# A change to a kernel

A Trainium2 kernel in raw Bass. Each change is traced through the code before it is run; then its result is given, and at the end why.

## The inputs

From the reference program:

~~~python
kernel_name = 'mk_vit_tower_d2_tok_img1024_r4_36c0ed'
~~~

The reference program's inputs, by name, type and shape:

~~~text
x: float32 [64, 3, 84, 84]
L0_tok_pixel_masks: float32 [4, 1, 168, 168]
L0_tok_conv_w: float32 [256, 3, 14, 14]
L0_tok_class_emb: float32 [256]
L0_tok_la_ln_q_g: float32 [256]
L0_tok_la_ln_q_b: float32 [256]
L0_tok_la_wq: float32 [256, 256]
L0_tok_la_ln_kv_g: float32 [256]
L0_tok_la_ln_kv_b: float32 [256]
L0_tok_la_wkv: float32 [256, 512]
L0_tok_la_proj_w: float32 [256, 256]
L0_tok_la_proj_b: float32 [256]
L0_tok_ga_ln_q_g: float32 [256]
L0_tok_ga_ln_q_b: float32 [256]
L0_tok_ga_wq: float32 [256, 256]
L0_tok_ga_ln_kv_g: float32 [256]
L0_tok_ga_ln_kv_b: float32 [256]
L0_tok_ga_wkv: float32 [256, 512]
L0_tok_ga_proj_w: float32 [256, 256]
L0_tok_ga_proj_b: float32 [256]
L0_tok_mod_w: float32 [256, 256]
L0_tok_mod_b: float32 [256]
L0_attn_w_attn: float32 [768, 256]
L0_attn_w_proj: float32 [256, 256]
L0_ffn_router: float32 [256, 8]
L0_ffn_experts_gate: float32 [8, 256, 128]
L0_ffn_experts_up: float32 [8, 256, 128]
L0_ffn_experts_down: float32 [8, 128, 256]
L0_ffn_shared_gate: float32 [256, 256]
L0_ffn_shared_up: float32 [256, 256]
L0_ffn_shared_down: float32 [256, 256]
L1_attn_Wq: float32 [256, 256]
L1_attn_Wk: float32 [256, 256]
L1_attn_Wv: float32 [256, 256]
L1_attn_Wo: float32 [256, 256]
L1_ffn_w_gate: float32 [1024, 256]
L1_ffn_w_up: float32 [1024, 256]
L1_ffn_w_down: float32 [256, 1024]
~~~

## The kernel

This version passes the check below. Parts that the changes do not touch are left out, as marked.

~~~python
from contextlib import ExitStack
import numpy as np
import concourse.bass as bass
from concourse import mybir
F32 = mybir.dt.float32
BF16 = mybir.dt.bfloat16
ALU = mybir.AluOpType
ACT = mybir.ActivationFunctionType
AX = mybir.AxisListType
P = 128
C = 256
KC = C // P
NB = 64
T = 5
NTOK = NB * T
CONV_K = 3 * 14 * 14
CK = 5
CP = 120
NPATCH = 9
X_LOADS = [0, 1, 3, 6, 9, 12, 15, 18]
NT = 2 * NPATCH
LH, LD = 8, 32
HH = 8
HD = 16
E = 8
NM = E + 2
INNER = 1024
NI = INNER // P
EPS = 1e-5
MAGIC = 12582912.0
BLK = [0, 2, 1, 3, 4]
ROWS = [P, P, NB]
NEG = -3.0e38
C_ID, C_FOLD, C_IDX, C_COS, C_SIN, C_END = 0, 128, 192, 200, 264, 328
W_Q, W_KV, W_P, W_M, W_GQ, W_GKV, W_GP, W_END = 0, 256, 768, 1024, 1280, 1536, 2048, 2304
R_LAP, R_GAP, R_MOD, R_CLS = range(4)
G_LQ, G_LKV, G_GQ, G_GKV = 0, 2, 4, 6
# ... lines 38 to 62 left out
LN_ORDER = ([("tile", i) for i in range(9)] + [("q", 0)] + [("tile", i) for i in range(9, 14)] + [("cls", 0)]
            + [("tile", i) for i in range(14, 18)] + [("q", 1), ("lo", 0), ("at0", 0), ("lo", 1), ("at0", 1)]
            + [("moe", 0), ("moe", 1), ("at0", 2), ("moe", 2)] + [(n, j) for n in ("at1", "ffn") for j in range(3)])
LN = {k: i for i, k in enumerate(LN_ORDER)}
NLN = len(LN_ORDER)
TRUNK_NORMS = ("at0", "moe", "at1", "ffn")
XN = {k: i for i, k in enumerate(k for k in LN_ORDER if k[0] in TRUNK_NORMS)}
POOL_INTS = 1
NAB = 2 * P
MOE_ORDER = [8, 9] + list(range(E))
FIRST_QKV = (0, 2, 1, 3, 4)
XT_BANK = {"at0": (0, 0, 0), "moe": (0, 1, 2), "at1": (0, 1, 3)}
QKV_BANK = [(3, 7, 2, 6, 2), (6, 7, 0, 1, 2)]
YT_BANK = [(0, 1, 2), (4, 5, 4)]
AO_BANK = [(7, 6, 2), (6, 7, 5)]
def vit_tower(nc, xk, cw, cst, sel_in, fcols, frows, tokw, at0w, at0p, router, moe_gu, moe_d,
              at1w, at1p, ffg, ffu, ffd, out):
    with ExitStack() as ctx:
        def sb(name, shape, dt=F32):
            return ctx.enter_context(nc.sbuf_tensor(name, shape, dt))
        def sem(name):
            return ctx.enter_context(nc.semaphore(name))
        def bc(ap, axis, n):
            shape = list(ap.shape)
            shape.insert(axis, n)
            return ap.unsqueeze(axis).broadcast_to(shape)
        bank = [ctx.enter_context(nc.psum_tensor(f"bank{i}", [P, 512], F32)) for i in range(8)]
# ... lines 90 to 112 left out
        kvb = sb("kvb", [P, 6 + NPATCH, C])
        hm = sb("hm", [P, 2, INNER])
        act_m = sb("act_m", [P, 2, NAB + P])
        hqT = sb("hqT", [P, NI, P], BF16)
# ... lines 117 to 127 left out
        G = sb("G", [P, KC, LH])
# ... lines 129 to 144 left out
                names = "abcd"[:len(shape)]
                dims = dict(zip(names[1:], shape[1:]))
                got.append(part.rearrange(f"p ({' '.join(names)}) -> p {' '.join(names)}", **dims))
                at += n
            assert at <= whole.shape[1]
            return got
        ffw_sb, at1w_sb, at1p_sb, dn_sb = views(
            x_sb[:, :, :].rearrange("p c n -> p (c n)"), (3, 2 * INNER), (KC, 2, 3 * P), (KC, C), (NM, C))
        qkv, aprod, y, yT = views(kvb[:, :, :].rearrange("p i n -> p (i n)"), (T, 3 * P), (T, P), (T, P), (KC, NTOK))
        th, act_a = views(lnT[:, :, :, :].rearrange("p i c n -> p (i c n)"), (2, 512), (2, 512))
        ffq_sb, xn, xT = views(pe[:, :, :].rearrange("p i n -> p (i n)"), (3, 2 * INNER, BF16), (3, C), (KC, NTOK))
        xqT, rot = views(prod[:, :, :].rearrange("p t n -> p (t n)"), (KC, NTOK, BF16), (2, 2 * HH, HD))
        gateq = ffq_sb[:, 0, :].rearrange("p (c n) -> p c n", c=KC)
        upq = ffq_sb[:, 1, :].rearrange("p (c n) -> p c n", c=KC)
        downq = ffq_sb[:, 2, :].rearrange("p (c n) -> p c n", c=NI)
        h = sb("h", [P, 3, C])
        S = sb("S", [P, T, HH, T])
        S1 = sb("S1", [P, T, HH])
        lg = sb("lg", [P, 3, E])
        rt = sb("rt", [P, 5, 3, E])
        rs = sb("rs", [P, 3, 3])
        c3 = sb("c3", [P, 2, 3, E], BF16)
        c3T = sb("c3T", [3 * E, NAB], BF16)
        cc = sb("cc", [P, E // 2])
        junk = sb("junk", [P, 2 * INNER], BF16)
        wsum = sb("wsum", [P, 5])
        wsc = sb("wsc", [P, 5])
        winv = sb("winv", [P, 5])
        wf = sb("wf", [P, 2])
        fx = sb("fx", [P, 8, 3])
        hmx = sb("hmx", [P, 3])
        stats = sb("stats", [P, NLN, 6])
        mv = sb("mv", [P, NLN, 2])
        veps = sb("veps", [P, NLN])
        rstd = sb("rstd", [P, NLN])
        nhalf = sb("nhalf", [P, 1])
        magic = sb("magic", [P, 2])
        ld_cst, ld_sel, ld_fc, ld_fr = (sem(n) for n in ("ld_cst", "ld_sel", "ld_fc", "ld_fr"))
        ld_x = [sem(f"ld_x{i}") for i in range(7)]
        ld_cw = [sem(f"ld_cw{i}") for i in range(2)]
        ld_tq, ld_tkv, ld_tp, ld_tg = (sem(n) for n in ("ld_tq", "ld_tkv", "ld_tp", "ld_tg"))
        ld_at0, ld_rt, ld_at1 = sem("ld_at0"), sem("ld_rt"), sem("ld_at1")
        ld_gu = [sem(f"ld_gu{i}") for i in range(3)]
        ld_dn = sem("ld_dn")
        ld_ff = sem("ld_ff")
        chain = sem("chain")
        pchain = sem("pchain")
        var_ready, rstd_ready = sem("var_ready"), sem("rstd_ready")
        consts_ready = sem("consts_ready")
        xh_ready = sem("xh_ready")
        norm_ready = sem("norm_ready")
        red_added = sem("red_added")
        pe_step = {k: sem("pe_" + k) for k in
                   ("conv", "T", "kv", "K", "V", "clsT", "gq", "qT", "q", "aggT", "proj", "loT", "mod",
                    "lnloT", "gv", "gs", "pT", "fold", "cls", "sumA")}
        ev = {k: sem("ev_" + k) for k in
              ("conv", "T", "kv", "clsT", "gq", "qT", "q", "aggT", "proj", "loT", "mod", "lnloT",
               "gs", "pgv", "pT", "fold", "cls", "sumA")}
        local_exp, local_arg = sem("local_exp"), sem("local_arg")
        scored = sem("scored")
        agg_ready = sem("agg_ready")
        g_ready = sem("g_ready")
        gexp, garg = sem("gexp"), sem("garg")
        gp_ready = sem("gp_ready")
        abs_done = sem("abs_done")
        intA = sem("intA")
        scaledB, intB = sem("scaledB"), sem("intB")
        xn_ready = sem("xn_ready")
        xnT_done, xT_ready = sem("xnT_done"), sem("xT_ready")
        qkv_done, qkv_ready = sem("qkv_done"), sem("qkv_ready")
        at_arg, at_exp = sem("at_arg"), sem("at_exp")
        rot_ready, rot_used = sem("rot_ready"), sem("rot_used")
        probs_ready = sem("probs_ready")
        y_ready, yT_done, yT_ready, ao_done = sem("y_ready"), sem("yT_done"), sem("yT_ready"), sem("ao_done")
        h_ready = sem("h_ready")
        rt_done, rt_arg, rt_exp, c3_ready, c3T_done, c3T_ready = (
            sem(n) for n in ("rt_done", "rt_arg", "rt_exp", "c3_ready", "c3T_done", "c3T_ready"))
        coef_done = sem("coef_done")
        acc_done = sem("acc_done")
        gu_done, th_ready, gu_used, act_ready, dn_done = (
            sem(n) for n in ("gu_done", "th_ready", "gu_used", "act_ready", "dn_done"))
        cgu_done, cth_ready, chid_ready, chT_done, cact_ready, cdn_done, cc_ready = (
            sem(n) for n in ("cgu_done", "cth_ready", "chid_ready", "chT_done", "cact_ready", "cdn_done", "cc_ready"))
        scB_ready = sem("scB_ready")
        xq_ready, xqT_done, xqT_ready = sem("xq_ready"), sem("xqT_done"), sem("xqT_ready")
        hs_ready = sem("hs_ready")
        fg_done, fth_ready, fg_used = sem("fg_done"), sem("fth_ready"), sem("fg_used")
        hq_ready, hqT_done, hqT_ready, fd_done = sem("hq_ready"), sem("hqT_done"), sem("hqT_ready"), sem("fd_done")
        tscale_ready = sem("tscale_ready")
        stored = sem("stored")
        STEPS = tokenizer_steps()
        block = ctx.enter_context(nc.Block())
        @block.sync
        def _(sp):
            xmain = xk.rearrange("(c p) n -> p c n", p=CP)
            cmain = cw.rearrange("(c p) n -> p c n", p=CP)
            def load_x(g):
                cols = slice(X_LOADS[g] * P, X_LOADS[g + 1] * P)
                sp.dma_start(x_sb[0:CP, :, cols], xmain[:, :, cols]).then_inc(ld_x[g], 16)
            load_x(0)
            sp.dma_start(cw_sb[:, 0:2, :], cmain[:, 0:2, :]).then_inc(ld_cw[0], 16)
            sp.dma_start(cw_sb[:, 2:CK, :], cmain[:, 2:CK, :]).then_inc(ld_cw[1], 16)
            load_x(1)
            load_x(2)
            sp.dma_start(fc[:, :, :], fcols).then_inc(ld_fc, 16)
            sp.dma_start(cst_sb[:, :], cst).then_inc(ld_cst, 16)
            load_x(3)
            sp.dma_start(tw[:, :, W_Q:W_KV], tokw[:, :, W_Q:W_KV]).then_inc(ld_tq, 16)
            sp.dma_start(tw[:, :, W_KV:W_P], tokw[:, :, W_KV:W_P]).then_inc(ld_tkv, 16)
            load_x(4)
            sp.dma_start(at0w_sb[:, :, :, :], at0w).then_inc(ld_at0, 16)
            sp.dma_start(at0p_sb[:, :, :], at0p).then_inc(ld_at0, 16)
            load_x(5)
            sp.dma_start(fr[:, :, :], bc(frows, 0, P)).then_inc(ld_fr, 16)
            load_x(6)
            sp.dma_start(tw[:, :, W_GQ:W_END], tokw[:, :, W_GQ:W_END]).then_inc(ld_tg, 16)
            sp.dma_start(tw[:, :, W_P:W_GQ], tokw[:, :, W_P:W_GQ]).then_inc(ld_tp, 16)
            sp.dma_start(router_sb[:, :, :], router).then_inc(ld_rt, 16)
            sp.dma_start(sel[:, :, :], sel_in).then_inc(ld_sel, 16)
            sp.dma_start(gu_sb[:, 8:10], moe_gu[:, 8:10]).then_inc(ld_gu[0], 16)
            sp.dma_start(gu_sb[:, 0:4], moe_gu[:, 0:4]).then_inc(ld_gu[1], 16)
            sp.dma_start(gu_sb[:, 4:8], moe_gu[:, 4:8]).then_inc(ld_gu[2], 16)
            sp.wait_ge(pe_step["conv"], NT)
            sp.dma_start(dn_sb[:, :, :], moe_d).then_inc(ld_dn, 16)
            for i, w in enumerate((ffg, ffu, ffd)):
                sp.dma_start(ffw_sb[:, i, :], w).then_inc(ld_ff, 16)
            sp.dma_start(at1w_sb[:, :, :, :], at1w).then_inc(ld_at1, 16)
            sp.dma_start(at1p_sb[:, :, :], at1p).then_inc(ld_at1, 16)
            for s in (0, 2, 1, 3, 4):
                j, half = BLK[s] // 2, BLK[s] % 2
                sp.wait_ge(h_ready, 9 + j + 1)
                sp.dma_start(out[:, s, :], h[half * NB:(half + 1) * NB, j, :]).then_inc(stored, 16)
            sp.wait_ge(stored, 16 * T)
        @block.tensor
        def _(te):
            def mm(o, l, r, c, n):
                return te.matmul(o, l, r, start=(c == 0), stop=(c == n - 1))
            def keep_warm(b, n):
                for _ in range(n):
                    te.matmul(bank[b][:, 0:P], ones[:, :], ones[:, :], start=True, stop=True)
            def turn(o, src, np_):
                for c in range(KC):
                    last = te.transpose(o[:, c, 0:np_], src[0:np_, c * P:(c + 1) * P], ident[0:np_, 0:np_])
                return last
            def chunks(b, n=P):
                return bank[b][:, 0:KC * P].rearrange("p (c n) -> p c n", c=KC)
            def conv(i):
                if i in X_LOADS:
                    te.wait_ge(ld_x[X_LOADS.index(i)], 16)
                if i >= 2:
                    te.wait_ge(ev["conv"], i - 1)
                cols = slice(i * P, (i + 1) * P)
                for c in range(CK):
                    if i == 0 and c in (0, 2):
                        te.wait_ge(ld_cw[c // 2], 16)
                    last = mm(bank[i % 2][:, 0:C], x_sb[0:CP, c, cols], cw_sb[:, c, :], c, CK)
                last.then_inc(pe_step["conv"], 1)
            def tile_T(i):
                te.wait_ge(norm_ready, i + 1)
                if i >= 2:
                    te.wait_ge(ev["T"], i - 1)
                if i == 0:
                    te.wait_ge(ld_cst, 16)
                turn(chunks(2 + i % 2), pe[:, i, :], P).then_inc(pe_step["T"], 1)
            def key_value(u, i, c0, c1):
                if u == 0:
                    te.wait_ge(ld_tkv, 16)
                te.wait_ge(ev["T"], i + 1)
                if u >= 2:
                    te.wait_ge(ev["kv"], u - 1)
                for c in range(KC):
                    last = mm(bank[4 + u % 2][:, 0:c1 - c0], lnT[:, i % NPATCH, c, :], tw[:, c, W_KV + c0:W_KV + c1], c, KC)
                return last
            def tile_kv(i):
                key_value(i, i, 0, 2 * C).then_inc(pe_step["kv"], 1)
            def tile_k(i):
                key_value(i, i, 0, C).then_inc(pe_step["K"], 1)
            def tile_v(i):
                key_value(i + NPATCH, i, C, 2 * C).then_inc(pe_step["V"], 1)
            def cls_T(_):
                te.wait_ge(ld_cst, 16)
                te.wait_ge(xh_ready, 2)
                te.wait_ge(ev["qT"], 1)
                turn(chunks(6), xh[:, 2, :], P).then_inc(pe_step["clsT"], 1)
# ... lines 329 to 335 left out
            def q_T(w):
                te.wait_ge(xh_ready, 1 + 2 * w)
                if w:
                    te.wait_ge(ev["aggT"], 1)
                turn(chunks(6), xh[:, w, :], P).then_inc(pe_step["qT"], 1)
# ... lines 341 to 348 left out
            def sum_a(_):
                te.wait_ge(abs_done, 2)
                te.wait_ge(consts_ready, 5)
                mm(bank[7][:, 0:2], ones[:, :], wsum[:, 0:2], 0, 1).then_inc(pe_step["sumA"], 1)
            def agg_T(w):
                te.wait_ge(agg_ready, w + 1)
                te.wait_ge(ev["lnloT"] if w else ev["clsT"], 1)
                turn(chunks(6), agg[:, :], P).then_inc(pe_step["aggT"], 1)
# ... lines 357 to 364 left out
            def lo_T(w):
                te.wait_ge(ev["proj"], w + 1)
                te.wait_ge(ev["aggT"] if w else ev["qT"], 2)
                turn(chunks(6), lo[:, w, :], P).then_inc(pe_step["loT"], 1)
            def mod(w):
                te.wait_ge(ev["loT"], w + 1)
                te.wait_ge(ev["proj"] if w else ev["q"], 2)
                for c in range(KC):
                    last = mm(bank[7][:, 0:C], loT[:, c, :], tw[:, c, W_M:W_GQ], c, KC)
                last.then_inc(pe_step["mod"], 1)
            def lnlo_T(w):
                te.wait_ge(xh_ready, 4 + w)
                te.wait_ge(ev["loT"], w + 1)
                turn(chunks(6), xh[:, w, :], P).then_inc(pe_step["lnloT"], 1)
# ... lines 379 to 399 left out
            def fold_halves(_):
                te.wait_ge(ev["pgv"], 1)
                for c in range(KC):
                    for w in range(2):
                        last = mm(bank[5][:, c * NB:(c + 1) * NB], pgv[:, w, c * P:(c + 1) * P], fold, w, 2)
                last.then_inc(pe_step["fold"], 1)
            def cls_out(_):
                te.wait_ge(ev["fold"], 1)
                for c in range(KC):
                    last = mm(bank[5][0:NB, C:2 * C], gfold[:, c, :], tw[:, c, W_GP:W_END], c, KC)
                last.then_inc(pe_step["cls"], 1)
            def tokens_T(n, j):
                te.wait_ge(xn_ready, XN[n, j] + 1)
                turn(chunks(XT_BANK[n][j]), xn[:, j, :], ROWS[j]).then_inc(xnT_done, 1)
# ... lines 414 to 421 left out
            def first_T(j):
                if j == 0:
                    te.wait_ge(ev["conv"], NT)
                else:
                    te.wait_ge(xT_ready, 1 if j == 1 else XN["moe", 0] + 1)
                tokens_T("at0", j)
# ... lines 428 to 446 left out
            def project(layer, j, wp):
                te.wait_ge(yT_ready, 3 * layer + (2 if j < 2 else 3))
                for c in range(KC):
                    last = mm(bank[AO_BANK[layer][j]][0:ROWS[j], 0:C], yT[:, c, j * P:j * P + ROWS[j]],
                              wp[:, c, :], c, KC)
                last.then_inc(ao_done, 1)
# ... lines 453 to 479 left out
            def coef_T():
                te.wait_ge(c3_ready, 1)
                bankb = bank[3][0:3 * E, 0:P].bitcast(BF16)
                for j in range(2):
                    last = te.transpose(bankb[:, j * P:(j + 1) * P], c3[:, j, :, :].rearrange("p a e -> p (a e)"), identb[:, :])
                last.then_inc(c3T_done, 1)
# ... lines 486 to 533 left out
            def class_T(q):
                te.wait_ge(chid_ready, q + 1)
                te.transpose(bank[4 + q % 2][:, 2 * P:3 * P], act_a[:, q % 2, NAB:NAB + P], ident).then_inc(chT_done, 1)
# ... lines 537 to 544 left out
            tokens_T("moe", 1)
            gate_up(0)
            route_logits(0)
            first_T(2)
            gate_up(1)
            first_qkv(4)
            gate_up(2)
            down(0)
            gate_up(3)
            down(1)
            te.wait_ge(ld_sel, 16)
            te.wait_ge(consts_ready, 5)
            coef_T()
            coef_rows(2)
            for i in range(4, NM):
                gate_up(i)
                if i == 6:
                    project(0, 2, at0p_sb)
                if i == 8:
                    route_logits(1)
                coef_rows(i - 1)
                down(i - 2)
                if i == 5:
                    y_T(0, 2)
                if i == 7:
                    tokens_T("moe", 2)
            class_gate_up(0)
            coef_rows(NM - 1)
            down(NM - 2)
            class_gate_up(1)
            down(NM - 1)
            class_T(0)
            class_T(1)
            class_down(0)
            class_gate_up(2)
            class_down(1)
            class_gate_up(3)
            te.wait_ge(ld_at1, 32)
            te.wait_ge(h_ready, 4)
            tokens_T("at1", 0)
            class_T(2)
            te.wait_ge(h_ready, 5)
            tokens_T("at1", 1)
            class_T(3)
            token_qkv(1, 0, at1w_sb)
            token_qkv(1, 1, at1w_sb)
            class_down(2)
            class_gate_up(4)
            class_down(3)
            token_qkv(1, 2, at1w_sb)
            class_T(4)
            token_qkv(1, 3, at1w_sb)
            class_down(4)
            keep_warm(3, 18)
            te.wait_ge(at_arg, 3)
            keep_warm(3, 2)
            tokens_T("at1", 2)
            token_qkv(1, 4, at1w_sb)
            keep_warm(3, 3)
            y_T(1, 0)
            keep_warm(3, 4)
            y_T(1, 1)
            project(1, 0, at1p_sb)
            project(1, 1, at1p_sb)
            keep_warm(3, 6)
            te.wait_ge(h_ready, 8)
            keep_warm(3, 10)
            def grid_T(j):
                te.wait_ge(xq_ready, j + 1)
                if j == 2:
                    te.wait_ge(xqT_ready, 2)
                turn(chunks(min(6 + j, 7)), xn[:, j, :], ROWS[j]).then_inc(xqT_done, 1)
            def ff_up(k):
                j, half = k // 2, k % 2
                te.wait_ge(xqT_ready, j + 1)
                if k >= 2:
                    te.wait_ge(fg_used, k - 1)
                for gu, wq in enumerate((gateq, upq)):
                    for c in range(KC):
                        last = mm(bank[2 * gu + k % 2][0:ROWS[j], :], xqT[:, c, j * P:j * P + ROWS[j]],
                                  wq[:, c, half * 512:(half + 1) * 512], c, KC)
                last.then_inc(fg_done, 1)
            def ff_down(j):
                r = ROWS[j]
                for half in range(2):
                    te.wait_ge(hs_ready, 2 * j + half + 1)
                    if j == 0 and half:
                        te.wait_ge(h_ready, 9)
                    if j:
                        te.wait_ge(hqT_ready, 2 * j - 1 + half)
                    for c in range(NI // 2):
                        k = half * NI // 2 + c
                        last = te.transpose(bank[4 + half][:, c * P:c * P + r], hm[0:r, j % 2, k * P:(k + 1) * P],
                                            ident[0:r, 0:r])
                    last.then_inc(hqT_done, 1)
                if j == 1:
                    te.wait_ge(xqT_ready, 3)
                if j == 2:
                    te.wait_ge(h_ready, 10)
                for c in range(NI):
                    if c % (NI // 2) == 0:
                        te.wait_ge(hqT_ready, 2 * j + 1 + c // (NI // 2))
                    last = mm(bank[6 + j % 2][0:r, 0:C], hqT[:, c, 0:r], downq[:, c, :], c, NI)
                last.then_inc(fd_done, 1)
            te.wait_ge(intB, 6)
            grid_T(0)
            ff_up(0)
            ff_up(1)
            grid_T(1)
            y_T(1, 2)
            project(1, 2, at1p_sb)
            ff_up(2)
            ff_up(3)
            ff_down(0)
            grid_T(2)
            ff_up(4)
            ff_up(5)
            ff_down(1)
            ff_down(2)
        @block.scalar
        def _(ac):
            def copy(o, i):
                return ac.activation(o, i, ACT.Copy)
            def chunks(b):
                return bank[b][:, 0:KC * P].rearrange("p (c n) -> p c n", c=KC)
            def affine(o, b, g):
                for c in range(KC):
                    last = ac.activation(o(c), chunks(b)[:, c, :], ACT.Identity,
                                         bias=fc[:, g + 1, c:c + 1], scale=fc[:, g, c:c + 1])
                return last
            def conv(i):
                ac.wait_ge(pe_step["conv"], i + 1)
                copy(pe[:, i, :], bank[i % 2][:, 0:C]).then_inc(ev["conv"], 1)
            def tile_T(i):
                ac.wait_ge(pe_step["T"], i + 1)
                if i == 0:
                    ac.wait_ge(ld_fc, 16)
                if i >= NPATCH:
                    ac.wait_ge(pe_step["kv"], i - NPATCH + 1)
                affine(lambda c: lnT[:, i % NPATCH, c, :], 2 + i % 2, G_LKV).then_inc(ev["T"], 1)
            def tile_kv(i):
                ac.wait_ge(pe_step["kv"], i + 1)
                if i >= 6:
                    ac.wait_ge(scored, i // 3 - 1)
                k, v = i % 6, 6 + i
                copy(kvb[:, k:v + 1:v - k, :], bank[4 + i % 2][:, :].rearrange("p (a n) -> p a n", a=2)
                     ).then_inc(ev["kv"], 1)
            def tile_k(i):
                ac.wait_ge(pe_step["K"], i - NPATCH + 1)
                ac.wait_ge(scored, i // 3 - 1)
                copy(kvb[:, i % 6, :], bank[4 + i % 2][:, 0:C]).then_inc(ev["kv"], 1)
            def tile_v(i):
                ac.wait_ge(pe_step["V"], i - NPATCH + 1)
                ac.wait_ge(agg_ready, 1)
                copy(kvb[:, 6 + i - NPATCH, :], bank[4 + (i + NPATCH) % 2][:, 0:C]).then_inc(ev["kv"], 1)
            def cls_T(_):
                ac.wait_ge(pe_step["clsT"], 1)
                affine(lambda c: clsT[:, c, :], 6, G_GQ).then_inc(ev["clsT"], 1)
            def cls_q(_):
                ac.wait_ge(pe_step["gq"], 1)
                copy(gq[:, :], bank[7][:, 0:C]).then_inc(ev["gq"], 1)
            def q_T(w):
                if w == 0:
                    ac.wait_ge(ld_fc, 16)
                ac.wait_ge(pe_step["qT"], w + 1)
                if w:
                    ac.wait_ge(pe_step["q"], w)
                affine(lambda c: qlnT[:, c, :], 6, G_LQ).then_inc(ev["qT"], 1)
            def q_mm(w):
                ac.wait_ge(pe_step["q"], w + 1)
                ac.activation(q_sb[:, w, :], bank[7][:, 0:C], ACT.Copy, scale=float(C) ** -0.5).then_inc(ev["q"], 1)
            def exp_local(w):
                ac.wait_ge(local_arg, w + 1)
                ac.activation(sc[:, :, :], sc[:, :, :], ACT.Exp).then_inc(local_exp, 1)
            def agg_T(w):
                ac.wait_ge(pe_step["aggT"], w + 1)
                copy(aggT[:, :, :], chunks(6)).then_inc(ev["aggT"], 1)
            def lo_T(w):
                ac.wait_ge(pe_step["loT"], w + 1)
                copy(loT[:, :, :], chunks(6)).then_inc(ev["loT"], 1)
            def lnlo_T(w):
                ac.wait_ge(pe_step["lnloT"], w + 1)
                affine(lambda c: lnloT[:, c, w, :], 6, G_GKV).then_inc(ev["lnloT"], 1)
            def abs_sums(lots, first):
                for n, (i, src) in enumerate(lots):
                    if first + n:
                        ac.wait_ge(abs_done, first + n)
                    ac.activation(junk[:, 0:src.shape[1]], src, ACT.Abs, accum_out=wsum[:, i:i + 1]).then_inc(abs_done, 1)
            def abs_b(k):
                ac.wait_ge(ld_ff, 48)
                abs_sums([(2 + k, ffw_sb[:, k, :])], 2 + k)
            def abs_a(_):
                ac.wait_ge(ld_at0, 32)
                abs_sums([(0, at0w_flat), (1, at0p_flat)], 0)
            def exp_global(_):
                ac.wait_ge(garg, 1)
                ac.activation(gsc[:, :, :], gsc[:, :, :], ACT.Exp, scale=float(C) ** -0.5).then_inc(gexp, 1)
            def fold_halves(_):
                ac.wait_ge(pe_step["fold"], 1)
                copy(gfold[:, :, :], bank[5][:, 0:KC * NB].rearrange("p (c n) -> p c n", c=KC)).then_inc(ev["fold"], 1)
            def tokens_T(n, j):
                ac.wait_ge(xnT_done, XN[n, j] + 1)
                r = ROWS[j]
                copy(xT[:, :, j * P:j * P + r], chunks(XT_BANK[n][j])[:, :, 0:r]).then_inc(xT_ready, 1)
            def token_qkv(layer, n, s):
                ac.wait_ge(qkv_done, T * layer + n + 1)
                copy(qkv[:, s, :], bank[QKV_BANK[layer][s]][:, 0:3 * P]).then_inc(qkv_ready, 1)
            def exp_scores(layer, k):
                part = S[:, 0:4, :, :] if k == 0 else S[:, 4, :, :]
                ac.wait_ge(at_arg, 2 * layer + k + 1)
                ac.activation(part, part, ACT.Exp, scale=wf[:, 0:1] if layer == 0 else HD ** -0.5).then_inc(at_exp, 1)
# ... lines 756 to 775 left out
            def route_exp(part):
                t = ((0, 2), (2, 3))[part]
                ac.wait_ge(rt_arg, part + 1)
                ac.activation(lg[:, t[0]:t[1], :], lg[:, t[0]:t[1], :], ACT.Exp).then_inc(rt_exp, 1)
            def coef_T():
                ac.wait_ge(c3T_done, 1)
                copy(c3T[:, :], bank[3][0:3 * E, 0:P].bitcast(BF16)).then_inc(c3T_ready, 1)
            def gate_tanh(i):
                ac.wait_ge(gu_done, i + 1)
                if i >= 2:
                    ac.wait_ge(gu_used, i - 1)
                ac.activation(th[:, i % 2, 0:NAB], bank[4 + i % 2][:, 0:NAB], ACT.Tanh, scale=0.5).then_inc(th_ready, 1)
            def class_tanh(q):
                ac.wait_ge(cgu_done, q + 1)
                ac.activation(th[:, q % 2, NAB:NAB + P], bank[4 + q % 2][:, 0:P], ACT.Tanh, scale=0.5
                              ).then_inc(cth_ready, 1)
            def class_T(q):
                ac.wait_ge(chT_done, q + 1)
                if q >= 2:
                    ac.wait_ge(cdn_done, q - 1)
                copy(act_m[:, q % 2, NAB:NAB + P], bank[4 + q % 2][:, 2 * P:3 * P]).then_inc(cact_ready, 1)
# ... lines 797 to 799 left out
            gate_tanh(1)
            token_qkv(0, 4, 4)
            abs_b(2)
            gate_tanh(2)
            gate_tanh(3)
            coef_T()
            exp_scores(0, 1)
            for i in range(4, NM):
                gate_tanh(i)
                if i == 8:
                    route_exp(1)
                if i == 4:
                    ac.wait_ge(scB_ready, 1)
                k, part = (i - 4) // 2, slice((i % 2) * INNER, (i % 2 + 1) * INNER)
                ac.activation(ffw_sb[:, k, part], ffw_sb[:, k, part], ACT.Copy,
                              scale=winv[:, 2 + k:3 + k]).then_inc(scaledB, 1)
                if i == 5:
                    y_T(0, 2)
                if i == 7:
                    tokens_T("moe", 2)
            class_tanh(0)
            class_tanh(1)
            class_T(0)
            class_T(1)
            class_tanh(2)
            class_tanh(3)
            tokens_T("at1", 0)
            class_T(2)
            tokens_T("at1", 1)
            class_T(3)
            token_qkv(1, 0, 0)
            token_qkv(1, 1, 1)
            class_tanh(4)
            token_qkv(1, 2, 2)
            class_T(4)
            token_qkv(1, 3, 3)
            exp_scores(1, 0)
            tokens_T("at1", 2)
            token_qkv(1, 4, 4)
            y_T(1, 0)
            y_T(1, 1)
            exp_scores(1, 1)
            ac.activation(junk[:, 0:1], magic[:, 0:1], ACT.Silu).then_inc(abs_done, 1)
            def grid_T(j):
                ac.wait_ge(xqT_done, j + 1)
                ac.activation(xqT[:, :, j * P:j * P + ROWS[j]], chunks(min(6 + j, 7))[:, :, 0:ROWS[j]], ACT.Identity,
                              bias=magic[:, 1:2]).then_inc(xqT_ready, 1)
            def ff_tanh(k):
                j = k // 2
                ac.wait_ge(fg_done, k + 1)
                ac.wait_ge(tscale_ready, j + 1)
                if k >= 2:
                    ac.wait_ge(fg_used, k - 1)
                r = ROWS[j]
                ac.activation(th[0:r, k % 2, :], bank[k % 2][0:r, :], ACT.Silu,
                              scale=fx[0:r, 3, j:j + 1]).then_inc(fth_ready, 1)
            def ff_grid(j):
                r = ROWS[j]
                ac.wait_ge(hq_ready, j + 1)
                for half in range(2):
                    o = hm[0:r, j % 2, half * 512:(half + 1) * 512]
                    ac.activation(o, o, ACT.Identity, bias=magic[0:r, 0:1], scale=fx[0:r, 6, j:j + 1]).then_inc(hs_ready, 1)
            def ff_T(j):
                r = ROWS[j]
                for half in range(2):
                    ac.wait_ge(hqT_done, 2 * j + half + 1)
                    if j:
                        ac.wait_ge(fd_done, j)
                    ac.activation(hqT[:, half * NI // 2:(half + 1) * NI // 2, 0:r],
                                  bank[4 + half][:, :].rearrange("p (c n) -> p c n", c=NI // 2)[:, :, 0:r],
                                  ACT.Identity, bias=magic[:, 1:2]).then_inc(hqT_ready, 1)
            grid_T(0)
            ff_tanh(0)
            ff_tanh(1)
            grid_T(1)
            y_T(1, 2)
            ff_tanh(2)
            ff_grid(0)
            ff_tanh(3)
            ff_T(0)
            grid_T(2)
            ff_tanh(4)
            ff_tanh(5)
            ff_grid(1)
            ff_T(1)
            ff_grid(2)
            ff_T(2)
        @block.gpsimd
        def _(po):
            links = [0]
            def link(ins):
                links[0] += 1
                ins.then_inc(pchain, 1)
                po.wait_ge(pchain, links[0])
            po.memset(nhalf[:, :], -0.5).then_inc(consts_ready, 1)
            po.memset(ones[:, :], 1.0).then_inc(consts_ready, 1)
            po.memset(magic[:, 0:1], MAGIC).then_inc(consts_ready, 1)
            po.memset(magic[:, 1:2], -MAGIC).then_inc(consts_ready, 1)
            po.memset(S[:, :, :, :], NEG).then_inc(consts_ready, 1)
            po.wait_ge(consts_ready, 5)
            def root(key):
                r = ROWS[key[1]] if key[0] in ("at0", "moe", "at1", "ffn") else P
                i = LN[key]
                po.wait_ge(var_ready, i + 1)
                link(po.tensor_scalar(veps[0:r, i:i + 1], mv[0:r, i, 1:2], EPS, None, ALU.add))
                po.tensor_tensor(rstd[0:r, i:i + 1], veps[0:r, i:i + 1], nhalf[0:r, :], ALU.pow).then_inc(rstd_ready, 1)
            def add_patch(i):
                w, t = i // NPATCH, i % NPATCH
                if t == 0:
                    return
                po.wait_ge(ev["conv"], i + 1)
                if t > 1:
                    po.wait_ge(red_added, 8 * w + t - 1)
                po.tensor_tensor(red[:, w, :], pe[:, i, :], pe[:, i - 1, :] if t == 1 else red[:, w, :],
                                 ALU.add).then_inc(red_added, 1)
            def class_values(layer):
                po.wait_ge(probs_ready, layer + 1)
                v = qkv[:, :, 2 * P:3 * P].rearrange("p s (h d) -> p s h d", d=HD)
                pr = bc(S[:, T - 1, :, :].rearrange("p h s -> p s h"), 3, HD)
                link(po.tensor_tensor(aprod[:, :, :].rearrange("p s (h d) -> p s h d", d=HD), v, pr, ALU.mult))
                for s in range(1, T):
                    last = po.tensor_tensor(y[:, T - 1, :], aprod[:, 0, :] if s == 1 else y[:, T - 1, :], aprod[:, s, :],
                                            ALU.add)
                    if s < T - 1:
                        link(last)
                last.then_inc(y_ready, 1)
            for key in LN_ORDER:
                if key == ("at1", 0):
                    break
                if key == ("moe", 2):
                    class_values(0)
                if key[0] == "tile" and key[1] < NT - 2:
                    add_patch(key[1])
                if key in (("tile", NT - 3), ("tile", NT - 2)):
                    add_patch(key[1] + 1)
                root(key)
            for u in range(POOL_INTS):
                k, part = u // 2, slice((u % 2) * INNER, (u % 2 + 1) * INNER)
                po.wait_ge(scaledB, u + 1)
                w = ffw_sb[:, k, part]
                link(po.tensor_scalar(w, w, MAGIC, MAGIC + 1.0, ALU.add, ALU.min))
                po.tensor_scalar(ffq_sb[:, k, part], w, MAGIC - 1.0, MAGIC, ALU.max, ALU.subtract).then_inc(intB, 1)
            for j in range(2):
                root(("at1", j))
            def swap_halves(s):
                half = HD // 2
                v = qkv[:, s, 0:2 * P].rearrange("p (g d) -> p g d", d=HD)
                sin = cst_sb[:, C_SIN + HD * (s - 1):C_SIN + HD * s]
                if s > 2:
                    po.wait_ge(rot_used, s - 2)
                po.wait_ge(qkv_ready, T + s + 1)
                po.tensor_tensor(rot[:, s % 2, :, 0:half], v[:, :, half:HD], bc(sin[:, 0:half], 1, 2 * HH),
                                 ALU.mult).then_inc(rot_ready, 1)
                po.tensor_tensor(rot[:, s % 2, :, half:HD], v[:, :, 0:half], bc(sin[:, half:HD], 1, 2 * HH),
                                 ALU.mult).then_inc(rot_ready, 1)
            for s in range(1, T):
                if s == T - 1:
                    root(("at1", 2))
                swap_halves(s)
            for j in range(2):
                root(("ffn", j))
            class_values(1)
            root(("ffn", 2))
        @block.vector
        def _(ve):
            links = [0]
            def link(ins):
                links[0] += 1
                ins.then_inc(chain, 1)
                ve.wait_ge(chain, links[0])
            def chunks(b):
                return bank[b][:, 0:KC * P].rearrange("p (c n) -> p c n", c=KC)
            def ln_stats(key, src, r=P):
                i = LN[key]
                link(ve.bn_stats(stats[0:r, i, :], src))
                ve.bn_aggr(mv[0:r, i, :], stats[0:r, i, :]).then_inc(var_ready, 1)
            def ln_norm(key, dst, src, r=P):
                i = LN[key]
                ve.wait_ge(rstd_ready, i + 1)
                return ve.tensor_scalar(dst, src, mv[0:r, i, 0:1], rstd[0:r, i:i + 1], ALU.subtract, ALU.mult)
            def class_row():
                ve.wait_ge(ld_fr, 16)
                ln_stats(("cls", 0), fr[:, R_CLS, :])
                ve.tensor_tensor(clsb[:, :], fr[0:NB, R_CLS, :], fr[0:NB, R_GAP, :], ALU.add)
                ln_norm(("cls", 0), xh[:, 2, :], fr[:, R_CLS, :]).then_inc(xh_ready, 1)
            def stats_tile(i):
                ve.wait_ge(ev["conv"], i + 1)
                ln_stats(("tile", i), pe[:, i, :])
            def norm_tile(i):
                w, t = i // NPATCH, i % NPATCH
                ve.wait_ge(red_added, 8 * w + max(t, 1))
                ln_norm(("tile", i), pe[:, i, :], pe[:, i, :]).then_inc(norm_ready, 1)
            def query_stats(w):
                ve.wait_ge(red_added, 8 * w + 8)
                link(ve.tensor_scalar(red[:, w, :], red[:, w, :], 1.0 / NPATCH, None, ALU.mult))
                ln_stats(("q", w), red[:, w, :])
            def query_norm(w):
                ln_norm(("q", w), xh[:, w, :], red[:, w, :]).then_inc(xh_ready, 1)
            def class_query():
                ve.wait_ge(ev["gq"], 1)
                link(ve.tensor_tensor(gprod[:, :, :], tw[:, :, W_GKV:W_GKV + C], bc(gq[:, :], 1, KC), ALU.mult))
                ve.tensor_reduce(G[:, :, :], gprod[:, :, :].rearrange("p c (h d) -> p c h d", d=LD), AX.X,
                                 ALU.add).then_inc(g_ready, 1)
# ... lines 1003 to 1012 left out
            def window_softmax(w):
# ... lines 1014 to 1018 left out
                link(ve.tensor_reduce(z, by_head, AX.X, ALU.add))
                link(ve.reciprocal(z, z))
                link(ve.tensor_tensor(sc[:, :, :], sc[:, :, :], bc(z, 1, NPATCH), ALU.mult))
            def weigh(t0, t1):
                return ve.tensor_tensor(prod[:, t0:t1, :].rearrange("p t (h d) -> p t h d", d=LD),
                                        kvb[:, 6 + t0:6 + t1, :].rearrange("p t (h d) -> p t h d", d=LD),
                                        bc(sc[:, t0:t1, :], 3, LD), ALU.mult)
            def window_values_first():
                ve.tensor_reduce(agg[:, :], prod[:, 0:NPATCH, :].rearrange("p t f -> p f t"), AX.X, ALU.add
                                 ).then_inc(agg_ready, 1)
                ve.wait_ge(agg_ready, 1)
# ... lines 1030 to 1046 left out
            def local_norm(w):
                ve.wait_ge(pe_step["qT"], w + 1)
                ln_norm(("lo", w), xh[:, w, :], lo[:, w, :]).then_inc(xh_ready, 1)
            def trunk_rows(w):
                ve.wait_ge(pe_step["mod"], w + 1)
                ve.tensor_tensor(h[:, w, :], bank[7][:, 0:C], fr[:, R_MOD, :], ALU.add).then_inc(ev["mod"], 1)
                ve.wait_ge(ev["mod"], w + 1)
                ln_stats(("at0", w), h[:, w, :])
            def trunk_norm(w):
                if w == 0:
                    ve.wait_ge(pe_step["T"], NT)
                ln_norm(("at0", w), xn[:, w, :], h[:, w, :]).then_inc(xn_ready, 1)
            def scales_a():
# ... lines 1060 to 1063 left out
                link(last)
                link(ve.reciprocal(winv[:, 0:2], wsc[:, 0:2]))
                link(ve.tensor_scalar(wf[:, 0:1], wsc[:, 0:1], wsc[:, 0:1], HD ** -0.5, ALU.mult, ALU.mult))
                ve.tensor_tensor(wf[:, 1:2], wsc[:, 0:1], wsc[:, 1:2], ALU.mult).then_inc(ev["sumA"], 1)
            def clipped_integers(o, w, top):
                link(ve.tensor_scalar(w, w, MAGIC, MAGIC + top, ALU.add, ALU.min))
                return ve.tensor_scalar(o, w, MAGIC - top, MAGIC, ALU.max, ALU.subtract)
            def integers_a():
                for i, w in enumerate((at0w_flat, at0p_flat)):
                    link(ve.tensor_scalar(w, w, winv[:, i:i + 1], MAGIC, ALU.mult, ALU.add))
                    link(ve.tensor_scalar(w, w, MAGIC - 2.0, MAGIC + 2.0, ALU.max, ALU.min))
                    ve.tensor_scalar(w, w, MAGIC, None, ALU.subtract).then_inc(intA, 1)
            for i in range(NT):
                stats_tile(i)
# ... lines 1078 to 1129 left out
            def softmax_part(k):
                t0, t1 = ((0, 4), (4, 5))[k]
                return (S[:, t0:t1, :, :].rearrange("p t h s -> p (t h) s"),
                        S1[:, t0:t1, :].rearrange("p t h -> p (t h)"))
            def softmax_shift(k):
                rows, m = softmax_part(k)
                link(ve.tensor_reduce(m, rows, AX.X, ALU.max))
                ve.tensor_tensor(rows, rows, bc(m, 2, T), ALU.subtract).then_inc(at_arg, 1)
            def softmax_divide(layer, k):
                rows, m = softmax_part(k)
                ve.wait_ge(at_exp, 2 * layer + k + 1)
                link(ve.tensor_reduce(m, rows, AX.X, ALU.add))
                link(ve.reciprocal(m, m))
                return ve.tensor_tensor(rows, rows, bc(m, 2, T), ALU.mult)
            def values(layer, t):
# ... lines 1145 to 1174 left out
            for t in range(4):
                values(0, t)
            link(ve.reciprocal(gsm[:, 2, :], gsm[:, 1, :]))
            ve.tensor_tensor(gsc[:, :, :], gsc[:, :, :], bc(gsm[:, 2, :], 1, 4), ALU.mult).then_inc(gp_ready, 1)
            ve.wait_ge(pe_step["pT"], 1)
# ... lines 1180 to 1187 left out
            def expert_norm(j):
                r = ROWS[j]
                ve.wait_ge(xnT_done, XN["at0", j] + 1)
                ln_norm(("moe", j), xn[0:r, j, :], h[0:r, j, :], r).then_inc(xn_ready, 1)
            def route(part):
# ... lines 1193 to 1206 left out
                def probabilities():
                    ve.wait_ge(rt_exp, part + 1)
                    link(ve.tensor_reduce(z, lgp, AX.X, ALU.add))
                    link(ve.reciprocal(z, z))
                    link(ve.tensor_tensor(prob, lgp, bc(z, 2, E), ALU.mult))
                def choose(k):
# ... lines 1213 to 1239 left out
            def expert(i):
# ... lines 1241 to 1245 left out
                if i >= 2:
# ... lines 1247 to 1251 left out
                    if i == 2:
                        link(ve.tensor_scalar(wsc[:, 2:5], bank[3][:, 384:387], 1.0 / (C * INNER), 1e-5,
                                              ALU.mult, ALU.max))
                        ve.reciprocal(winv[:, 2:5], wsc[:, 2:5]).then_inc(scB_ready, 1)
                    ve.tensor_tensor(act_m[:, i % 2, 0:NAB], a, bank[3][:, 0:NAB], ALU.mult).then_inc(act_ready, 1)
                else:
# ... lines 1258 to 1266 left out
            def clear_scores():
                ve.wait_ge(y_ready, T)
                link(ve.memset(S[:, :, :, :], NEG))
            def integers_b(u):
                k, part = u // 2, slice((u % 2) * INNER, (u % 2 + 1) * INNER)
                ve.wait_ge(scaledB, u + 1)
                clipped_integers(ffq_sb[:, k, part], ffw_sb[:, k, part], 1.0).then_inc(intB, 1)
# ... lines 1274 to 1279 left out
            def attention_norm(j):
                r = ROWS[j]
                ln_norm(("at1", j), xn[0:r, j, :], h[0:r, j, :], r).then_inc(xn_ready, 1)
# ... lines 1283 to 1292 left out
            expert(1)
            probabilities()
            choose(0)
            choose(1)
            split()
            shift, probabilities, choose, halves = route(1)
            beside = {2: [lambda: softmax_divide(0, 1).then_inc(probs_ready, 1)],
                      5: [lambda: add_attention(0, 2)], 6: [lambda: expert_norm(2), clear_scores],
                      7: [shift], 8: [probabilities, lambda: choose(0)], 9: [lambda: choose(1), halves]}
            for i in range(2, NM):
                expert(i)
                for part in beside.get(i, []):
                    part()
            class_expert(0)
            ve.wait_ge(cc_ready, 1)
            class_expert(1)
            add_experts(0)
            add_experts(1)
            attention_norm(0)
            attention_norm(1)
            class_expert(2)
            class_expert(3)
            integers_b(1)
            integers_b(2)
            score(1, 1, 0)
            integers_b(3)
            score(1, 2, 1)
            class_expert(4)
            integers_b(4)
            integers_b(5)
            score(1, 3, 2)
            add_experts(2)
            score(1, 4, 3)
            softmax_shift(0)
            attention_norm(2)
            link(softmax_divide(1, 0))
            for t in range(4):
                values(1, t)
            score(1, 5, 4)
            softmax_shift(1)
            ve.memset(fx[:, 0, :], 1.0)
            add_attention(1, 0)
            add_attention(1, 1)
            softmax_divide(1, 1).then_inc(probs_ready, 1)
            amax, sx, unit, gscale, least, hsize, sh, fo = (fx[:, i] for i in range(8))
            def grid_tokens(j0, j1):
                cols = slice(j0, j1)
                for j in range(j0, j1):
                    r = ROWS[j]
                    ln_norm(("ffn", j), xn[0:r, j, :], h[0:r, j, :], r).then_inc(xn_ready, 1)
                for j in range(j0, j1):
                    r = ROWS[j]
                    ve.wait_ge(xn_ready, 9 + j + 1)
                    last = ve.tensor_reduce(amax[0:r, j:j + 1], xn[0:r, j, :], AX.X, ALU.max, apply_absolute_value=True)
                link(last)
                link(ve.tensor_scalar(amax[:, cols], amax[:, cols], 1.0 / 127.0, 1e-5 / 127.0, ALU.mult, ALU.max))
                link(ve.reciprocal(sx[:, cols], amax[:, cols]))
                for j in range(j0, j1):
                    r = ROWS[j]
                    ve.tensor_scalar(xn[0:r, j, :], xn[0:r, j, :], sx[0:r, j:j + 1], MAGIC, ALU.mult, ALU.add
                                     ).then_inc(xq_ready, 1)
                for j in range(j0, j1):
                    ve.tensor_scalar(gscale[:, j:j + 1], amax[:, j:j + 1], wsc[:, 2:3], None, ALU.mult
                                     ).then_inc(tscale_ready, 1)
                    last = ve.tensor_scalar(unit[:, j:j + 1], amax[:, j:j + 1], wsc[:, 3:4], None, ALU.mult)
                return last
            def least_sizes(j0, j1, units):
                cols = slice(j0, j1)
                link(units)
                link(ve.reciprocal(least[:, cols], unit[:, cols]))
                link(ve.tensor_scalar(least[:, cols], least[:, cols], 1e-5 / 127.0, None, ALU.mult))
            def ff_act(k):
                j, half = k // 2, k % 2
                r = ROWS[j]
                ve.wait_ge(fth_ready, k + 1)
                if j == 2:
                    ve.wait_ge(hqT_done, 2)
                o = hm[0:r, j % 2, half * 512:(half + 1) * 512]
                ve.tensor_tensor(o, th[0:r, k % 2, :], bank[2 + k % 2][0:r, :], ALU.mult).then_inc(fg_used, 1)
            def ff_scale(j):
                r = ROWS[j]
                col = slice(j, j + 1)
                ve.wait_ge(fg_used, 2 * j + 2)
                link(ve.tensor_reduce(hmx[0:r, col], hm[0:r, j % 2, :], AX.X, ALU.max, apply_absolute_value=True))
                link(ve.tensor_scalar(hsize[0:r, col], hmx[0:r, col], 1.0 / 127.0, least[0:r, col], ALU.mult, ALU.max))
                ve.reciprocal(sh[0:r, col], hsize[0:r, col]).then_inc(hq_ready, 1)
                link(ve.tensor_scalar(fo[0:r, col], hsize[0:r, col], unit[0:r, col], wsc[0:r, 4:5], ALU.mult, ALU.mult))
            def ff_out(j):
                r = ROWS[j]
                ve.wait_ge(fd_done, j + 1)
                ve.scalar_tensor_tensor(h[0:r, j, :], bank[6 + j % 2][0:r, 0:C], fo[0:r, j:j + 1], h[0:r, j, :],
                                        ALU.mult, ALU.add).then_inc(h_ready, 1)
            grid_tokens(0, 1)
            least_sizes(0, 2, grid_tokens(1, 2))
            ff_act(0)
            ff_act(1)
            ff_scale(0)
            add_attention(1, 2)
            ff_act(2)
            least_sizes(2, 3, grid_tokens(2, 3))
            ff_act(3)
            ff_scale(1)
            ff_act(4)
            ff_act(5)
            ff_scale(2)
            ff_out(0)
            ff_out(1)
            ff_out(2)
def kernel(**inputs):
    import ml_dtypes
    import concourse.bacc as _bacc
    from concourse.bass_utils import run_bass_kernel_spmd as _run
    a = {k: np.asarray(v) for k, v in inputs.items()}
    def rows(w):
        return w.reshape(w.shape[0] // P, P, w.shape[1]).transpose(1, 0, 2)
    xk = a["x"].reshape(NB, 3, 2, 3, 14, 2, 3, 14).transpose(1, 4, 7, 5, 3, 6, 2, 0).reshape(CONV_K, NT * P)
    cw = a["L0_tok_conv_w"].reshape(C, CONV_K).T
    xk, cw = (np.concatenate([m, np.zeros((CK * CP - CONV_K, m.shape[1]), m.dtype)]) for m in (xk, cw))
    t = lambda n: a["L0_tok_" + n]
    tokw = rows(np.concatenate([t("la_wq"), t("la_wkv"), t("la_proj_w"), t("mod_w"), t("ga_wq"), t("ga_wkv"),
                                t("ga_proj_w")], axis=1))
    fcols = np.stack([t(n) for n in ("la_ln_q_g", "la_ln_q_b", "la_ln_kv_g", "la_ln_kv_b", "ga_ln_q_g", "ga_ln_q_b",
                                     "ga_ln_kv_g", "ga_ln_kv_b")]).reshape(8, KC, P).transpose(2, 0, 1)
    frows = np.stack([t("la_proj_b"), t("ga_proj_b"), t("mod_b"), t("class_emb")])
    def halves(w):
        return rows(w.T.reshape(C, 3, 2, P).transpose(0, 2, 1, 3).reshape(C, 6 * P)).reshape(P, KC, 2, 3 * P)
    at1 = np.concatenate([a["L1_attn_Wq"], a["L1_attn_Wk"], a["L1_attn_Wv"]])
    eg, eu = (a["L0_ffn_experts_" + n].transpose(1, 0, 2) for n in ("gate", "up"))
    sg, su = (a["L0_ffn_shared_" + n].reshape(C, 2, P) for n in ("gate", "up"))
    gu = np.stack([np.concatenate([eg, sg], axis=1), np.concatenate([eu, su], axis=1)], axis=2)
    moe_gu = gu.reshape(KC, P, NM, 2, P).transpose(1, 2, 3, 0, 4)
    moe_d = np.concatenate([a["L0_ffn_experts_down"], a["L0_ffn_shared_down"].reshape(2, P, C)]).transpose(1, 0, 2)
    cst = np.zeros((P, C_END), np.float32)
    cst[:, C_ID:C_ID + P] = np.eye(P)
    cst[:, C_FOLD:C_FOLD + NB] = np.tile(np.eye(NB), (2, 1))
    cst[:, C_IDX:C_IDX + E] = np.arange(E, 0, -1)
    freq = (1.0 / np.float32(10000.0) ** (np.arange(0, HD, 2, dtype=np.float32) / HD)).astype(np.float32)
    ang = np.arange(1, T, dtype=np.float32)[:, None] * freq[None, :]
    cst[:, C_COS:C_SIN] = np.concatenate([np.cos(ang), np.cos(ang)], axis=1).reshape(1, -1)
    cst[:, C_SIN:C_END] = np.concatenate([-np.sin(ang), np.sin(ang)], axis=1).reshape(1, -1)
    sel = np.zeros((3 * E, E, P), ml_dtypes.bfloat16)
    for k in range(3 * E):
        sel[k, k % E, :] = 1
    ins = {"xk": xk, "cw": cw, "cst": cst, "sel": sel, "fcols": fcols, "frows": frows, "tokw": tokw,
           "at0w": halves(a["L0_attn_w_attn"]), "at0p": rows(a["L0_attn_w_proj"].T), "router": rows(a["L0_ffn_router"]),
           "moe_gu": moe_gu, "moe_d": moe_d, "at1w": halves(at1), "at1p": rows(a["L1_attn_Wo"].T),
           "ffg": rows(a["L1_ffn_w_gate"].T).reshape(P, -1), "ffu": rows(a["L1_ffn_w_up"].T).reshape(P, -1),
           "ffd": rows(a["L1_ffn_w_down"].T).reshape(P, -1)}
    nc = _bacc.Bacc("TRN2", target_bir_lowering=False, num_devices=1)
    arrays, args = {}, []
    for name, v in ins.items():
        v = np.ascontiguousarray(v)
        arrays[f"in_{name}"] = v
        args.append(nc.dram_tensor(f"in_{name}", v.shape, mybir.dt.from_np(v.dtype), kind="ExternalInput").ap())
    out = nc.dram_tensor("out_0", (NB, T, C), F32, kind="ExternalOutput").ap()
    vit_tower(nc, *args, out)
    r = _run(nc, [arrays], core_ids=[0])
    return r.results[0]["out_0"]
~~~

## The check

Each version is built for the chip and then run in the instruction-level simulator with its race detector on. The run must end, and the outputs must be finite and agree with the reference within bounds. A version can fail by a data race, a semaphore race, a deadlock, NaN or inf, wrong values, a read of memory that it has not written, or a refusal by the build. The simulator fills memory that was never written with NaN and refuses most reads of bytes that still belong to an earlier tile.

## Change 1, to the kernel above

~~~diff
--- before.py
+++ after.py
@@ -882,7 +882,6 @@
             ff_tanh(5)
             ff_grid(1)
             ff_T(1)
-            ff_grid(2)
             ff_T(2)
         @block.gpsimd
         def _(po):
@@ -1375,7 +1374,13 @@
                 ve.wait_ge(fg_used, 2 * j + 2)
                 link(ve.tensor_reduce(hmx[0:r, col], hm[0:r, j % 2, :], AX.X, ALU.max, apply_absolute_value=True))
                 link(ve.tensor_scalar(hsize[0:r, col], hmx[0:r, col], 1.0 / 127.0, least[0:r, col], ALU.mult, ALU.max))
-                ve.reciprocal(sh[0:r, col], hsize[0:r, col]).then_inc(hq_ready, 1)
+                if j < 2:
+                    ve.reciprocal(sh[0:r, col], hsize[0:r, col]).then_inc(hq_ready, 1)
+                else:
+                    link(ve.reciprocal(sh[0:r, col], hsize[0:r, col]))
+                    for half in range(2):
+                        o = hm[0:r, 0, half * 512:(half + 1) * 512]
+                        ve.tensor_scalar(o, o, sh[0:r, col], MAGIC, ALU.mult, ALU.add).then_inc(hs_ready, 1)
                 link(ve.tensor_scalar(fo[0:r, col], hsize[0:r, col], unit[0:r, col], wsc[0:r, 4:5], ALU.mult, ALU.mult))
             def ff_out(j):
                 r = ROWS[j]
~~~

### Trace

1. The diff, hunk by hunk.
 - Scalar block: `ff_grid(2)` is removed after `ff_T(1)`. It held a wait `hq_ready >= 3`, two activations on `hm[0:64, 0, ...]` using `fx[0:64, 6, 2:3]`, and two increments of `hs_ready`.
 - Vector block, `ff_scale`: for j < 2 the reciprocal still increments `hq_ready`. For j = 2 the reciprocal is linked on `chain`, and two `tensor_scalar` instructions update both halves of `hm[0:64, 0, :]` in place, each incrementing `hs_ready`.

2. Do the totals still add up? `hq_ready` now ends at 2, and its remaining waits are `ac.wait_ge(hq_ready, j + 1)` for j = 0, 1, so at most 2. `hs_ready` gets 2 + 2 from the scalar engine and 2 from the vector engine, 6 in all. The tensor engine's last wait is `2 * j + half + 1` = 6. No wait lacks its count, so no hang comes from the totals.

3. Are the new operands legal and written? `o` is fp32 SBUF, 64 partitions by 512, starting at partition 0, source equal to destination exactly. `sh[0:r, col]` is `fx[0:64, 6, 2:3]`, an fp32 [P, 1] pointer scalar, and `MAGIC` is an immediate. The reciprocal writing `sh` is linked, so its completion is waited for before the read; the Trainium skill says a same-engine read-after-write needs such a wait on the Vector engine, and it is present.

4. Is `hm[0:64, 0, :]` safe to rewrite? It is written by `ff_act(4)` and `ff_act(5)`; `ve.wait_ge(fg_used, 2 * j + 2)` = 6 covers both writes. The reduce that reads it is linked. Earlier readers are the transposes of `ff_down(0)`, and `ff_act(4)` waits `hqT_done >= 2`. Those transposes themselves waited `hs_ready` 1 and 2, so both `ff_grid(0)` writes precede too. Row 0 closes on these waits.

5. Is the value the same? Before: `Identity` with scale `sh` and bias MAGIC. Now: multiply, then add MAGIC. A second rounding could move a near-tie by one integer step, which is small against the bounds. Nothing else in the arithmetic changes: `ff_T(2)` still subtracts MAGIC via `magic[:, 1:2]`.

6. Who can satisfy each `hs_ready` wait? In `ff_down(j)` the tensor engine runs `te.wait_ge(hs_ready, 2 * j + half + 1)`: 1, 2 for j = 0; 3, 4 for j = 1; 5, 6 for j = 2. The meaning of 3 and 4 is that `ff_grid(1)` has written the halves of `hm[:, 1, :]`. That holds only if the vector increments cannot arrive before the scalar engine's third and fourth.

7. Is the vector pair ordered after `ff_grid(1)`? Scalar order: `ff_tanh(4)`, `ff_tanh(5)`, `ff_grid(1)`, `ff_T(1)`, `ff_T(2)`. Vector order: `ff_scale(1)`, `ff_act(4)`, `ff_act(5)`, `ff_scale(2)`. Its waits there are `fth_ready` 5 and 6, `hqT_done` 2, `fg_used` 6 and its own chain. `fth_ready` reaches 6 at `ff_tanh(5)`, which stands before `ff_grid(1)` on the scalar queue. `hqT_done` 2 belongs to `ff_down(0)`. `fg_used` and `chain` come from the vector engine itself. None implies that `ff_grid(1)` has started. The vector engine's next wait on later work is `ff_out(0)`, after the increments.

8. The value by hand: after `ff_grid(0)` the count is 2. Scalar finishes `ff_tanh(5)`; vector performs `ff_act(5)` and `ff_scale(2)`, giving 3 and 4, while `ff_grid(1)` may still be outstanding. The wait for 3 in `ff_down(1)` could then pass and the transposes could read `hm[:, 1, :]` before its scaling. In the likely timing scalar leads: the vector engine has a 512-element product, a 1024-element reduce and several linked small operations first, so finite correct values are probable. The ambiguity remains regardless of that timing.

9. Previously every `hs_ready` increment came from the one scalar queue in order, so value 3 named one instruction. The mixed use of `intB` differs: its printed wait asks for the full 6, which needs all increments.

10. Forecast: build, space, counts and row 0 accesses hold. The fault is the wait for `hs_ready` 3 and 4, which increments of two unordered engines can meet. The consequent read race on `hm[:, 1, :]` follows only from that ambiguous wait, so a semaphore race should be reported first.

Verdict before the run: it fails with a semaphore race (chance of passing: 6 in 100).

### Result

The version failed with a semaphore race.

~~~text
SemaphoreRace: DVE (I-2426) increments semaphore 222:hs_ready from 4 to 5 and is not ordered after PE (I-925)'s wait for it >= 3, which can be met by Activation (I-1358) (incremented it to 3) and also by this update: on hardware the wait may pass after either.
~~~

## Trying a fix

Steps 7 and 8 found it: DVE I-2426 is the first `tensor_scalar` of `ff_scale(2)`, PE I-925 waits at 3 in `ff_down(1)`, and Activation I-1358 belongs to `ff_grid(1)`. The repair can order the vector pair after both `ff_grid(1)` increments; a wait for 4 does.

~~~diff
--- before.py
+++ after.py
@@ -1379,4 +1379,5 @@
                 else:
                     link(ve.reciprocal(sh[0:r, col], hsize[0:r, col]))
+                    ve.wait_ge(hs_ready, 4)
                     for half in range(2):
                         o = hm[0:r, 0, half * 512:(half + 1) * 512]
~~~

Only the scalar engine can bring `hs_ready` to 4, so the vector increments now follow every increment that the waits for 1 to 4 counted. `ff_grid(1)` needs `hq_ready` 2 from the earlier `ff_scale(1)`, and `ff_tanh(5)` needs only `fg_used` 4, so no cycle forms. The total stays 6. The remaining risk is a hidden fault or the extra rounding, both small. Chance of passing: 95 in 100.

The patched version passed the check.

The pass confirms that the wait for 4 leaves no race or deadlock in the simulator; the patched version was not run on a chip. It cures the fault, but gives up overlap: the vector pair may no longer run beside `ff_grid(1)`. A separate semaphore for the pair would keep it. The forecast's "needs only `fg_used` 4" is false: `ff_tanh(5)` also waits for `fg_done` 6 and `tscale_ready` 3, both reachable without the pair.

## Why change 1 failed

The rule that decides the case is this: for a wait for at least a count, an increment that the wait did not count, but that could meet it in place of one that it counted, is safe only when it is ordered after the wait or after the increments that the wait counted. The message applies it. Before the change, the scalar queue's order put `ff_grid(2)` after `ff_grid(1)`.

A chip could give wrong values. By the code, an early pass lets the transpose read `hm[:, 1, :]` unscaled or half written. Not run.

The trace in hindsight. Steps 6 and 7 decided it and hold on the point that matters: they asked which increments can meet the waits for 3 and 4, then showed that none of the vector engine's waits before the pair reaches past `ff_tanh(5)`. Step 7's last sentence is false in one detail: `ff_out(0)` waits for `fd_done` 1 from `ff_down(0)`, which stands before `ff_up(5)` on the tensor queue and so is not later work. The first wait that needs `ff_grid(1)` is the one in `ff_out(1)`, also after the increments. Step 8 guessed that "in the likely timing scalar leads", and the message agrees, since the vector increment went from 4 to 5; it also confirms that the ambiguity counts without a wrong value being seen. Step 9's full count for `intB` recounts to 6: one on the Pool queue and five from `integers_b(1)` to `integers_b(5)`. The first result does not settle step 5's view of the second rounding; the pass of the patched version, which keeps that arithmetic, does so for these inputs in the simulator.

To carry over. When a change moves one increment of a shared semaphore to another engine, check every earlier intermediate wait on that semaphore: matching totals are not enough if the new increment is ordered neither after those waits nor after the increments that they count.
